# A change to a kernel

A Trainium2 kernel in raw Bass. Each change is traced through the code before it is run; then its result is given, and at the end why.

## The inputs

From the reference program:

~~~python
kernel_name = 'mk_dlrm_tower_d1_rec_r8_782db6'
~~~

The reference program's inputs, by name, type and shape:

~~~text
dense_ctx: float32 [2048, 16]
ids: int32 [2048, 32]
tbl_0: float32 [125000, 64]
tbl_1: float32 [1000, 64]
tbl_2: float32 [1000, 64]
tbl_3: float32 [1250, 64]
tbl_4: float32 [12500, 64]
tbl_5: float32 [1000, 64]
tbl_6: float32 [1250, 64]
tbl_7: float32 [12500, 64]
tbl_8: float32 [1250, 64]
tbl_9: float32 [1000, 64]
tbl_10: float32 [12500, 64]
tbl_11: float32 [1250, 64]
tbl_12: float32 [125000, 64]
tbl_13: float32 [125000, 64]
tbl_14: float32 [12500, 64]
tbl_15: float32 [12500, 64]
tbl_16: float32 [1000, 64]
tbl_17: float32 [12500, 64]
tbl_18: float32 [1000, 64]
tbl_19: float32 [1250, 64]
tbl_20: float32 [1000, 64]
tbl_21: float32 [12500, 64]
tbl_22: float32 [12500, 64]
tbl_23: float32 [1250, 64]
tbl_24: float32 [1000, 64]
tbl_25: float32 [1250, 64]
tbl_26: float32 [1000, 64]
tbl_27: float32 [1000, 64]
tbl_28: float32 [1000, 64]
tbl_29: float32 [1250, 64]
tbl_30: float32 [1000, 64]
tbl_31: float32 [1250, 64]
W_top1: float32 [544, 512]
b_top1: float32 [512]
W_top2: float32 [512, 256]
b_top2: float32 [256]
W_top3: float32 [256, 1]
L0_rec_kernels: float32 [496, 64, 64]
~~~

## The kernel

This version passes the check below.

~~~python
from contextlib import ExitStack
import concourse.bass as bass
from concourse import mybir
B, F, D = 2048, 32, 64
DENSE, H1, H2 = 16, 512, 256
P = 128
NQ = 4
QB = B // NQ
TILES = QB // P
STAGES = F // 2
GATHERS = 2 * TILES
GR = 4
PR = 7
MR = 3
def pair_index(i, j):
    return i * F - i * (i + 1) // 2 + j - i - 1
DOUBLES = []
FIRST = []
for _a in range(STAGES):
    FIRST.append(len(DOUBLES))
    DOUBLES += [(_a, _a, _m, _m) for _m in range(_a)]
    if _a % 2:
        DOUBLES.append((_a - 1, _a, _a - 1, _a))
ND = len(DOUBLES)
GROUP = 4
NG = ND // GROUP
QUADS = ND // 2
BATCH = [[("u", 2 * g), ("u", 2 * g + 1)] for g in range(NG)]
for _s, _g in enumerate((19, 22, 27, 29)):
    BATCH[_g].append(("s", _s))
BLOCK_ENDS = [1, 9, 17, 24, 31]
BLOCK_OF = [sum(g > e for e in BLOCK_ENDS) for g in range(NG)]
NB = len(BLOCK_ENDS)
ROW = {}
for _b in range(NB):
    _all = [x for g in range(NG) if BLOCK_OF[g] == _b for x in BATCH[g]]
    assert len(_all) <= 16
    for _n, _x in enumerate(_all):
        ROW[_x] = (_b, _n, len(_all))
DENSE_ROW = 16
SUMS_UPTO = [sum(1 for h in range(g + 1) for k, _ in BATCH[h] if k == "s") for g in range(NG)]
K_LOADS = [4, 4, 8] + [16] * 7
K_OF = [n for n, size in enumerate(K_LOADS) for _ in range(size)]
BEFORE, AFTER = {}, {}
def group_of_stage(q, a):
    return 14 + 32 * (q - 1) + 2 * a
for _a in range(STAGES):
    _g = 0 if _a < 3 else min(FIRST[_a] // GROUP - (_a > 5), (4 * _a - 7) // 3)
    BEFORE.setdefault((0, _g), []).append(("x", 0, _a))
for _q in range(1, NQ):
    for _n in range(H1 // P):
        AFTER.setdefault((_q, 1 + 2 * _n), []).append(("h1", _q - 1, _n))
    for _n in range(H2 // P):
        AFTER.setdefault((_q, 9 + 2 * _n), []).append(("h2", _q - 1, _n))
    AFTER.setdefault((_q, 13), []).append(("y", _q - 1, 0))
    for _a in range(STAGES):
        AFTER.setdefault(divmod(group_of_stage(_q, _a), NG), []).append(("x", _q, _a))
ORDER = [e for q in range(NQ) for g in range(NG) for e in BEFORE.get((q, g), []) + AFTER.get((q, g), [])]
PLACE = {e: n for n, e in enumerate(ORDER)}
def z_slot(q, b):
    return NB if b == 0 and q % 2 else b
def dlrm_tower(nc, ids, tables, kmat, dense_t, w1, b1, w2, b2, w3, out):
    fp32, i32 = mybir.dt.float32, mybir.dt.int32
    ALU = mybir.AluOpType
    ACT = mybir.ActivationFunctionType
    ctx = ExitStack()
    with ctx:
        def sb(name, shape, dt=fp32):
            return ctx.enter_context(nc.sbuf_tensor(name, shape, dt))
        def pb(name, shape, dt=fp32):
            return ctx.enter_context(nc.psum_tensor(name, shape, dt))
        def sem(name):
            return ctx.enter_context(nc.semaphore(name))
        k_sb = sb("k_sb", [P, ND, P])
        x_t = sb("x_t", [P, 2, STAGES, QB])
        gathered = sb("gathered", [P, GR, TILES, 2, D])
        prod = sb("prod", [P, PR, 2, QB])
        z_sb = sb("z_sb", [P, NB + 1, QB])
        w1_sb = sb("w1_sb", [P, NB, H1])
        w2_sb = sb("w2_sb", [P, H1 // P, H2])
        h1_sb = sb("h1_sb", [P, H1 // P, QB])
        h2_sb = sb("h2_sb", [P, H2 // P, QB])
        y_sb = sb("y_sb", [1, QB])
        idx = sb("idx", [P, NQ * F * TILES], i32)
        ident = sb("ident", [P, P])
        sel = sb("sel", [P, 62])
        b1_sb = sb("b1_sb", [P, H1 // P])
        b2_sb = sb("b2_sb", [P, H2 // P])
        w3_sb = sb("w3_sb", [P, H2 // P])
        m_ps = pb("m_ps", [P, MR, 2, QB])
        acc = pb("acc", [P, QB])
        tr = pb("tr", [P, QB])
        zeroed = sem("zeroed")
        consts_ready = sem("consts_ready")
        sel_zeroed = sem("sel_zeroed")
        idx_loaded = sem("idx_loaded")
        k_loaded = [sem(f"k_loaded{n}") for n in range(len(K_LOADS))]
        small_loaded = sem("small_loaded")
        weights_loaded = sem("weights_loaded")
        dense_loaded = sem("dense_loaded")
        stage_gathered = [sem(f"stage_gathered{r}") for r in range(GR)]
        tr_filled = sem("tr_filled")
        tr_kept = sem("tr_kept")
        unit_done = sem("unit_done")
        prod_ready = sem("prod_ready")
        reduced = sem("reduced")
        summed = sem("summed")
        z_kept = sem("z_kept")
        h1_summed = sem("h1_summed")
        h1_ready = sem("h1_ready")
        h2_summed = sem("h2_summed")
        h2_ready = sem("h2_ready")
        y_summed = sem("y_summed")
        y_ready = sem("y_ready")
        y_stored = sem("y_stored")
        LAST = NQ - 1
        def place(what, q, n):
            return PLACE[what, q, n] + 1
        block = ctx.enter_context(nc.Block())
        @block.gpsimd
        def _(pool):
            nc.gpsimd.memset(ident[:], 0.0).then_inc(zeroed, 1)
            pool.wait_ge(zeroed, 1)
            nc.gpsimd.affine_select(out=ident[:], in_=ident[:], compare_op=ALU.not_equal, fill=1.0,
                                    base=0, pattern=[[-1, P]], channel_multiplier=1).then_inc(consts_ready, 1)
            pool.wait_ge(idx_loaded, 16)
            for G in range(NQ * STAGES):
                q, a = divmod(G, STAGES)
                if G >= GR:
                    pool.wait_ge(tr_filled, place("x", *divmod(G - GR, STAGES)))
                for n in range(GATHERS):
                    t, f = divmod(n, 2)
                    if q:
                        pool.wait_ge(prod_ready, GROUP * (group_of_stage(q, a) - 3) + n)
                    col = ((q * STAGES + a) * 2 + f) * TILES + t
                    nc.gpsimd.indirect_dma_start(
                        out=gathered[:, G % GR, t, f, :], out_offset=None, in_=tables[2 * (STAGES - 1 - a) + f],
                        in_offset=bass.IndirectOffsetOnAxis(ap=idx[:, col:col + 1], axis=0),
                    ).then_inc(stage_gathered[G % GR], 16)
        @block.sync
        def _(sp):
            sp.dma_start(idx[:], ids).then_inc(idx_loaded, 16)
            at = 0
            for n, size in enumerate(K_LOADS):
                sp.dma_start(k_sb[:, at:at + size, :], kmat[:, at * P:(at + size) * P].rearrange("p (d n) -> p d n", n=P)).then_inc(k_loaded[n], 16)
                at += size
            sp.dma_start(b1_sb[:], b1).then_inc(small_loaded, 16)
            sp.dma_start(b2_sb[:], b2).then_inc(small_loaded, 16)
            sp.dma_start(w3_sb[:], w3).then_inc(small_loaded, 16)
            sp.dma_start(w1_sb[:], w1.rearrange("(k p) n -> p k n", p=P)).then_inc(weights_loaded, 16)
            sp.dma_start(w2_sb[:], w2.rearrange("(k p) n -> p k n", p=P)).then_inc(weights_loaded, 16)
            for q in range(NQ):
                sp.wait_ge(z_kept, q * NB + 1)
                sp.dma_start(z_sb[DENSE_ROW:DENSE_ROW + DENSE, z_slot(q, 0), :],
                             dense_t[:, q * QB:(q + 1) * QB]).then_inc(dense_loaded, 16)
                if q:
                    sp.wait_ge(tr_kept, place("y", q - 1, 0))
                    sp.dma_start(out[:, (q - 1) * QB:q * QB], y_sb[:]).then_inc(y_stored, 16)
            sp.wait_ge(y_ready, 1)
            sp.dma_start(out[:, LAST * QB:NQ * QB], y_sb[:]).then_inc(y_stored, 16)
            sp.wait_ge(y_stored, 16 * NQ)
        @block.scalar
        def _(act):
            def keep_x(q, a):
                act.wait_ge(tr_filled, place("x", q, a))
                if q >= 2 and a == 0:
                    act.wait_ge(prod_ready, (q - 1) * ND)
                    act.wait_ge(reduced, (q - 1) * QUADS)
                    act.wait_ge(summed, (q - 1) * 4)
                nc.scalar.activation(x_t[:, q % 2, a, :], tr[:], ACT.Copy).then_inc(tr_kept, 1)
            def keep_h1(q, n):
                act.wait_ge(tr_filled, place("h1", q, n))
                nc.scalar.activation(h1_sb[:, n, :], tr[:], ACT.Relu, bias=b1_sb[:, n:n + 1]).then_inc(tr_kept, 1)
            def keep_h2(q, n):
                act.wait_ge(tr_filled, place("h2", q, n))
                nc.scalar.activation(h2_sb[:, n, :], tr[:], ACT.Relu, bias=b2_sb[:, n:n + 1]).then_inc(tr_kept, 1)
            def keep_y(q):
                act.wait_ge(tr_filled, place("y", q, 0))
                if q:
                    act.wait_ge(y_stored, 16 * q)
                nc.scalar.activation(y_sb[:], tr[0:1, :], ACT.Copy).then_inc(tr_kept, 1)
            def keep(what, q, n):
                if what == "x":
                    keep_x(q, n)
                elif what == "h1":
                    keep_h1(q, n)
                elif what == "h2":
                    keep_h2(q, n)
                else:
                    keep_y(q)
            def keep_z(q, g):
                b = BLOCK_OF[g]
                act.wait_ge(reduced, q * QUADS + 2 * (g + 1))
                if SUMS_UPTO[g]:
                    act.wait_ge(summed, q * 4 + SUMS_UPTO[g])
                nc.scalar.activation(z_sb[:, z_slot(q, b), :], acc[:], ACT.Copy).then_inc(z_kept, 1)
            act.wait_ge(small_loaded, 48)
            for q in range(NQ):
                for g in range(NG):
                    for what in BEFORE.get((q, g), ()):
                        keep(*what)
                    if g - 1 in BLOCK_ENDS:
                        keep_z(q, g - 1)
                    if g == 0 and q:
                        keep_z(q - 1, NG - 1)
                    for what in AFTER.get((q, g), ()):
                        keep(*what)
            keep_z(LAST, NG - 1)
            for n in range(H1 // P):
                act.wait_ge(h1_summed, n + 1)
                nc.scalar.activation(h1_sb[:, n, :], m_ps[:, n // 2, n % 2, :], ACT.Relu,
                                     bias=b1_sb[:, n:n + 1]).then_inc(h1_ready, 1)
            for n in range(H2 // P):
                act.wait_ge(h2_summed, n + 1)
                nc.scalar.activation(h2_sb[:, n, :], m_ps[:, 2, n, :], ACT.Relu,
                                     bias=b2_sb[:, n:n + 1]).then_inc(h2_ready, 1)
            act.wait_ge(y_summed, 1)
            act.wait_ge(y_stored, 16 * LAST)
            nc.scalar.activation(y_sb[:], tr[0:1, :], ACT.Copy).then_inc(y_ready, 1)
        @block.vector
        def _(dve):
            nc.vector.memset(sel[:], 0.0).then_inc(sel_zeroed, 1)
            dve.wait_ge(sel_zeroed, 1)
            nc.vector.memset(sel[0:D, 30:31], 1.0).then_inc(consts_ready, 1)
            nc.vector.memset(sel[D:P, 31:32], 1.0).then_inc(consts_ready, 1)
            for q in range(NQ):
                for d in range(ND):
                    p, (_, _, u0, u1) = q * ND + d, DOUBLES[d]
                    dve.wait_ge(unit_done, p + 1)
                    if p >= PR:
                        dve.wait_ge(reduced, (p - PR) // 2 + 1)
                    if u0 == u1:
                        other = x_t[:, q % 2, u0, :].unsqueeze(1).to_broadcast([P, 2, QB])
                    else:
                        other = x_t[:, q % 2, u0:u1 + 1, :]
                    nc.vector.tensor_tensor(prod[:, p % PR, :, :], m_ps[:, p % MR, :, :], other, ALU.mult).then_inc(prod_ready, 1)
        @block.tensor
        def _(pe):
            pe.wait_ge(consts_ready, 3)
            def free_tr(what, q, n):
                if PLACE[what, q, n]:
                    pe.wait_ge(tr_kept, PLACE[what, q, n])
            def transpose(q, a):
                G = q * STAGES + a
                pe.wait_ge(stage_gathered[G % GR], (G // GR + 1) * GATHERS * 16)
                free_tr("x", q, a)
                for t in range(TILES):
                    last = nc.tensor.transpose(tr[:, t * P:(t + 1) * P],
                                               gathered[:, G % GR, t, :, :].rearrange("p f d -> p (f d)"), ident[:])
                last.then_inc(tr_filled, 1)
            def layer1(q, n, to, done):
                for b in range(NB):
                    last = nc.tensor.matmul(to, w1_sb[:, b, n * P:(n + 1) * P], z_sb[:, z_slot(q, b), :],
                                            start=(b == 0), stop=(b == NB - 1))
                last.then_inc(done, 1)
            def layer2(n, to, done):
                for c in range(H1 // P):
                    last = nc.tensor.matmul(to, w2_sb[:, c, n * P:(n + 1) * P], h1_sb[:, c, :],
                                            start=(c == 0), stop=(c == H1 // P - 1))
                last.then_inc(done, 1)
            def layer3(to, done):
                for c in range(H2 // P):
                    last = nc.tensor.matmul(to, w3_sb[:, c:c + 1], h2_sb[:, c, :],
                                            start=(c == 0), stop=(c == H2 // P - 1))
                last.then_inc(done, 1)
            def fill(what, q, n):
                if what == "x":
                    transpose(q, n)
                    return
                free_tr(what, q, n)
                if what == "h1":
                    if n == 0:
                        pe.wait_ge(weights_loaded, 32)
                        pe.wait_ge(z_kept, (q + 1) * NB)
                        pe.wait_ge(dense_loaded, 16 * (q + 1))
                    layer1(q, n, tr[:], tr_filled)
                elif what == "h2":
                    pe.wait_ge(tr_kept, place("h1", q, H1 // P - 1))
                    layer2(n, tr[:], tr_filled)
                else:
                    pe.wait_ge(tr_kept, place("h2", q, H2 // P - 1))
                    layer3(tr[0:1, :], tr_filled)
            def multiply(q, d):
                p, (a0, a1, _, _) = q * ND + d, DOUBLES[d]
                if q == 0:
                    pe.wait_ge(k_loaded[K_OF[d]], 16)
                if d == 0 or a1 != DOUBLES[d - 1][1]:
                    pe.wait_ge(tr_kept, place("x", q, a1))
                if p >= MR:
                    pe.wait_ge(prod_ready, p - MR + 1)
                nc.tensor.matmul(m_ps[:, p % MR, 0, :], k_sb[0:D, d, :], x_t[0:D, q % 2, a0, :], start=True, stop=True)
                nc.tensor.matmul(m_ps[:, p % MR, 1, :], k_sb[D:P, d, :], x_t[D:P, q % 2, a1, :],
                                 start=True, stop=True).then_inc(unit_done, 1)
            def reduce(q, g):
                if g == 0 or g - 1 in BLOCK_ENDS:
                    done = q * NB + BLOCK_OF[g]
                    if done:
                        pe.wait_ge(z_kept, done)
                for kind, n in BATCH[g]:
                    b, row, rows = ROW[kind, n]
                    if kind == "u":
                        pe.wait_ge(prod_ready, q * ND + 2 * n + 2)
                    else:
                        pe.wait_ge(tr_kept, place("x", q, 4 * n + 3))
                    for c in range(4):
                        data = prod[:, (q * ND + 2 * n + c // 2) % PR, c % 2, :] if kind == "u" else x_t[:, q % 2, 4 * n + c, :]
                        last = nc.tensor.matmul(acc[c * 32:c * 32 + 32, :], sel[:, 30 - 2 * row:62 - 2 * row], data,
                                                start=(row == 0), stop=(row == rows - 1))
                    last.then_inc(reduced if kind == "u" else summed, 1)
            for q in range(NQ):
                for g in range(NG):
                    for what in BEFORE.get((q, g), ()):
                        fill(*what)
                    for d in range(GROUP * g, GROUP * (g + 1)):
                        multiply(q, d)
                    if g:
                        reduce(q, g - 1)
                    elif q:
                        reduce(q - 1, NG - 1)
                    for what in AFTER.get((q, g), ()):
                        fill(*what)
            reduce(LAST, NG - 1)
            pe.wait_ge(dense_loaded, 16 * NQ)
            pe.wait_ge(z_kept, NQ * NB)
            for n in range(H1 // P):
                layer1(LAST, n, m_ps[:, n // 2, n % 2, :], h1_summed)
            pe.wait_ge(h1_ready, H1 // P)
            for n in range(H2 // P):
                layer2(n, m_ps[:, 2, n, :], h2_summed)
            pe.wait_ge(h2_ready, H2 // P)
            pe.wait_ge(tr_kept, len(ORDER))
            layer3(tr[0:1, :], y_summed)
def kernel(**inputs):
    import numpy as np
    import concourse.bacc as bacc
    from concourse.bass_utils import run_bass_kernel_spmd
    ids = np.asarray(inputs["ids"])
    k_in = np.asarray(inputs["L0_rec_kernels"])
    w1_in = np.asarray(inputs["W_top1"])
    ids_l = ids.reshape(NQ, TILES, P, STAGES, 2)[:, :, :, ::-1, :].transpose(2, 0, 3, 4, 1)
    k_l = np.zeros((P, ND, P), k_in.dtype)
    w1_l = np.zeros((NB, P, H1), w1_in.dtype)
    for d, (a0, a1, u0, u1) in enumerate(DOUBLES):
        b, row, _ = ROW["u", d // 2]
        for half, (a, u) in enumerate(((a0, u0), (a1, u1))):
            i = 2 * (STAGES - 1 - a) + half
            for t in range(2):
                j = 2 * (STAGES - 1 - u) + t
                if i == j or (u0 != u1 and t == half):
                    continue
                p = pair_index(min(i, j), max(i, j))
                k_l[half * D:half * D + D, d, t * D:t * D + D] = k_in[p] if i < j else k_in[p].T
                w1_l[b, 32 * ((d % 2) * 2 + half) + 2 * row + t] = w1_in[F + p]
    for a in range(STAGES):
        b, row, _ = ROW["s", a // 4]
        for t in range(2):
            w1_l[b, 32 * (a % 4) + 2 * row + t] = w1_in[2 * (STAGES - 1 - a) + t]
    w1_l[0, DENSE_ROW:DENSE_ROW + DENSE] = w1_in[w1_in.shape[0] - DENSE:]
    arrays = {
        "ids": np.ascontiguousarray(ids_l).reshape(P, NQ * F * TILES),
        "kmat": k_l.reshape(P, ND * P),
        "dense_t": np.ascontiguousarray(np.asarray(inputs["dense_ctx"]).T),
        "w1": w1_l.reshape(NB * P, H1),
        "b1": np.ascontiguousarray(np.asarray(inputs["b_top1"]).reshape(H1 // P, P).T),
        "w2": np.ascontiguousarray(inputs["W_top2"]),
        "b2": np.ascontiguousarray(np.asarray(inputs["b_top2"]).reshape(H2 // P, P).T),
        "w3": np.ascontiguousarray(np.asarray(inputs["W_top3"]).reshape(H2 // P, P).T),
    }
    for f in range(F):
        arrays[f"tbl_{f}"] = np.ascontiguousarray(inputs[f"tbl_{f}"])
    nc = bacc.Bacc("TRN2", target_bir_lowering=False, num_devices=1)
    aps = {name: nc.dram_tensor(f"in_{name}", a.shape, mybir.dt.from_np(a.dtype), kind="ExternalInput").ap()
           for name, a in arrays.items()}
    out = nc.dram_tensor("out_y", (1, B), mybir.dt.float32, kind="ExternalOutput").ap()
    dlrm_tower(nc, aps["ids"], [aps[f"tbl_{f}"] for f in range(F)], aps["kmat"], aps["dense_t"],
               aps["w1"], aps["b1"], aps["w2"], aps["b2"], aps["w3"], out)
    r = run_bass_kernel_spmd(nc, [{f"in_{n}": a for n, a in arrays.items()}], core_ids=[0])
    return np.asarray(r.results[0]["out_y"]).reshape(B, 1)
~~~

## The check

Each version is built for the chip and then run in the instruction-level simulator with its race detector on. The run must end, and the outputs must be finite and agree with the reference within bounds. A version can fail by a data race, a semaphore race, a deadlock, NaN or inf, wrong values, a read of memory that it has not written, or a refusal by the build. The simulator fills memory that was never written with NaN and refuses most reads of bytes that still belong to an earlier tile.

## Change 1, to the kernel above

~~~diff
--- before.py
+++ after.py
@@ -10,6 +10,7 @@
 STAGES = F // 2
 GATHERS = 2 * TILES
 GR = 4
+IN_FLIGHT = 4
 PR = 7
 MR = 3
 def pair_index(i, j):
@@ -25,20 +26,12 @@
 GROUP = 4
 NG = ND // GROUP
 QUADS = ND // 2
-BATCH = [[("u", 2 * g), ("u", 2 * g + 1)] for g in range(NG)]
-for _s, _g in enumerate((19, 22, 27, 29)):
-    BATCH[_g].append(("s", _s))
-BLOCK_ENDS = [1, 9, 17, 24, 31]
-BLOCK_OF = [sum(g > e for e in BLOCK_ENDS) for g in range(NG)]
-NB = len(BLOCK_ENDS)
-ROW = {}
-for _b in range(NB):
-    _all = [x for g in range(NG) if BLOCK_OF[g] == _b for x in BATCH[g]]
-    assert len(_all) <= 16
-    for _n, _x in enumerate(_all):
-        ROW[_x] = (_b, _n, len(_all))
-DENSE_ROW = 16
-SUMS_UPTO = [sum(1 for h in range(g + 1) for k, _ in BATCH[h] if k == "s") for g in range(NG)]
+GROUPS_OF_BLOCK = 8
+NB = NG // GROUPS_OF_BLOCK
+SUM_ROWS = F
+ZLAST = SUM_ROWS + DENSE
+def row_of(quad):
+    return quad // (2 * GROUPS_OF_BLOCK), quad % (2 * GROUPS_OF_BLOCK)
 K_LOADS = [4, 4, 8] + [16] * 7
 K_OF = [n for n, size in enumerate(K_LOADS) for _ in range(size)]
 BEFORE, AFTER = {}, {}
@@ -55,14 +48,15 @@
     AFTER.setdefault((_q, 13), []).append(("y", _q - 1, 0))
     for _a in range(STAGES):
         AFTER.setdefault(divmod(group_of_stage(_q, _a), NG), []).append(("x", _q, _a))
+    AFTER.setdefault((_q, 15), []).append(("s", _q, 0))
+AFTER.setdefault((0, NG - 1), []).append(("s", 0, 0))
 ORDER = [e for q in range(NQ) for g in range(NG) for e in BEFORE.get((q, g), []) + AFTER.get((q, g), [])]
 PLACE = {e: n for n, e in enumerate(ORDER)}
-def z_slot(q, b):
-    return NB if b == 0 and q % 2 else b
 def dlrm_tower(nc, ids, tables, kmat, dense_t, w1, b1, w2, b2, w3, out):
     fp32, i32 = mybir.dt.float32, mybir.dt.int32
     ALU = mybir.AluOpType
     ACT = mybir.ActivationFunctionType
+    AX = mybir.AxisListType
     ctx = ExitStack()
     with ctx:
         def sb(name, shape, dt=fp32):
@@ -76,7 +70,8 @@
         gathered = sb("gathered", [P, GR, TILES, 2, D])
         prod = sb("prod", [P, PR, 2, QB])
         z_sb = sb("z_sb", [P, NB + 1, QB])
-        w1_sb = sb("w1_sb", [P, NB, H1])
+        z_nat = sb("z_nat", [P, 2, TILES, SUM_ROWS])
+        w1_sb = sb("w1_sb", [P, NB + 1, H1])
         w2_sb = sb("w2_sb", [P, H1 // P, H2])
         h1_sb = sb("h1_sb", [P, H1 // P, QB])
         h2_sb = sb("h2_sb", [P, H2 // P, QB])
@@ -104,7 +99,7 @@
         unit_done = sem("unit_done")
         prod_ready = sem("prod_ready")
         reduced = sem("reduced")
-        summed = sem("summed")
+        x_summed = sem("x_summed")
         z_kept = sem("z_kept")
         h1_summed = sem("h1_summed")
         h1_ready = sem("h1_ready")
@@ -128,10 +123,15 @@
                 q, a = divmod(G, STAGES)
                 if G >= GR:
                     pool.wait_ge(tr_filled, place("x", *divmod(G - GR, STAGES)))
+                    pool.wait_ge(x_summed, G - GR + 1)
                 for n in range(GATHERS):
                     t, f = divmod(n, 2)
                     if q:
                         pool.wait_ge(prod_ready, GROUP * (group_of_stage(q, a) - 3) + n)
+                    before = G * GATHERS + n - IN_FLIGHT
+                    if before >= 0:
+                        ring, back = before // GATHERS % GR, before // GATHERS // GR
+                        pool.wait_ge(stage_gathered[ring], (back * GATHERS + before % GATHERS + 1) * 16)
                     col = ((q * STAGES + a) * 2 + f) * TILES + t
                     nc.gpsimd.indirect_dma_start(
                         out=gathered[:, G % GR, t, f, :], out_offset=None, in_=tables[2 * (STAGES - 1 - a) + f],
@@ -150,9 +150,9 @@
             sp.dma_start(w1_sb[:], w1.rearrange("(k p) n -> p k n", p=P)).then_inc(weights_loaded, 16)
             sp.dma_start(w2_sb[:], w2.rearrange("(k p) n -> p k n", p=P)).then_inc(weights_loaded, 16)
             for q in range(NQ):
-                sp.wait_ge(z_kept, q * NB + 1)
-                sp.dma_start(z_sb[DENSE_ROW:DENSE_ROW + DENSE, z_slot(q, 0), :],
-                             dense_t[:, q * QB:(q + 1) * QB]).then_inc(dense_loaded, 16)
+                if q:
+                    sp.wait_ge(tr_kept, place("h1", q - 1, H1 // P - 1))
+                sp.dma_start(z_sb[SUM_ROWS:ZLAST, NB, :], dense_t[:, q * QB:(q + 1) * QB]).then_inc(dense_loaded, 16)
                 if q:
                     sp.wait_ge(tr_kept, place("y", q - 1, 0))
                     sp.dma_start(out[:, (q - 1) * QB:q * QB], y_sb[:]).then_inc(y_stored, 16)
@@ -166,7 +166,6 @@
                 if q >= 2 and a == 0:
                     act.wait_ge(prod_ready, (q - 1) * ND)
                     act.wait_ge(reduced, (q - 1) * QUADS)
-                    act.wait_ge(summed, (q - 1) * 4)
                 nc.scalar.activation(x_t[:, q % 2, a, :], tr[:], ACT.Copy).then_inc(tr_kept, 1)
             def keep_h1(q, n):
                 act.wait_ge(tr_filled, place("h1", q, n))
@@ -179,33 +178,35 @@
                 if q:
                     act.wait_ge(y_stored, 16 * q)
                 nc.scalar.activation(y_sb[:], tr[0:1, :], ACT.Copy).then_inc(tr_kept, 1)
+            def keep_sums(q):
+                act.wait_ge(tr_filled, place("s", q, 0))
+                nc.scalar.activation(z_sb[0:SUM_ROWS, NB, :], tr[0:SUM_ROWS, :], ACT.Copy).then_inc(tr_kept, 1)
             def keep(what, q, n):
                 if what == "x":
                     keep_x(q, n)
+                elif what == "s":
+                    keep_sums(q)
                 elif what == "h1":
                     keep_h1(q, n)
                 elif what == "h2":
                     keep_h2(q, n)
                 else:
                     keep_y(q)
-            def keep_z(q, g):
-                b = BLOCK_OF[g]
-                act.wait_ge(reduced, q * QUADS + 2 * (g + 1))
-                if SUMS_UPTO[g]:
-                    act.wait_ge(summed, q * 4 + SUMS_UPTO[g])
-                nc.scalar.activation(z_sb[:, z_slot(q, b), :], acc[:], ACT.Copy).then_inc(z_kept, 1)
+            def keep_z(q, b):
+                act.wait_ge(reduced, q * QUADS + 2 * GROUPS_OF_BLOCK * (b + 1))
+                nc.scalar.activation(z_sb[:, b, :], acc[:], ACT.Copy).then_inc(z_kept, 1)
             act.wait_ge(small_loaded, 48)
             for q in range(NQ):
                 for g in range(NG):
                     for what in BEFORE.get((q, g), ()):
                         keep(*what)
-                    if g - 1 in BLOCK_ENDS:
-                        keep_z(q, g - 1)
+                    if g and g % GROUPS_OF_BLOCK == 0:
+                        keep_z(q, g // GROUPS_OF_BLOCK - 1)
                     if g == 0 and q:
-                        keep_z(q - 1, NG - 1)
+                        keep_z(q - 1, NB - 1)
                     for what in AFTER.get((q, g), ()):
                         keep(*what)
-            keep_z(LAST, NG - 1)
+            keep_z(LAST, NB - 1)
             for n in range(H1 // P):
                 act.wait_ge(h1_summed, n + 1)
                 nc.scalar.activation(h1_sb[:, n, :], m_ps[:, n // 2, n % 2, :], ACT.Relu,
@@ -223,17 +224,33 @@
             dve.wait_ge(sel_zeroed, 1)
             nc.vector.memset(sel[0:D, 30:31], 1.0).then_inc(consts_ready, 1)
             nc.vector.memset(sel[D:P, 31:32], 1.0).then_inc(consts_ready, 1)
+            def sum_x(q, a):
+                G = q * STAGES + a
+                dve.wait_ge(stage_gathered[G % GR], (G // GR + 1) * GATHERS * 16)
+                if q >= 2 and a == 0:
+                    dve.wait_ge(tr_filled, place("s", q - 2, 0))
+                nc.vector.tensor_reduce(z_nat[:, q % 2, :, 2 * a:2 * a + 2], gathered[:, G % GR, :, :, :],
+                                        axis=AX.X, op=ALU.add).then_inc(x_summed, 1)
+            def product(q, d):
+                p, (_, _, u0, u1) = q * ND + d, DOUBLES[d]
+                dve.wait_ge(unit_done, p + 1)
+                if p >= PR:
+                    dve.wait_ge(reduced, (p - PR) // 2 + 1)
+                if u0 == u1:
+                    other = x_t[:, q % 2, u0, :].unsqueeze(1).to_broadcast([P, 2, QB])
+                else:
+                    other = x_t[:, q % 2, u0:u1 + 1, :]
+                nc.vector.tensor_tensor(prod[:, p % PR, :, :], m_ps[:, p % MR, :, :], other, ALU.mult).then_inc(prod_ready, 1)
             for q in range(NQ):
-                for d in range(ND):
-                    p, (_, _, u0, u1) = q * ND + d, DOUBLES[d]
-                    dve.wait_ge(unit_done, p + 1)
-                    if p >= PR:
-                        dve.wait_ge(reduced, (p - PR) // 2 + 1)
-                    if u0 == u1:
-                        other = x_t[:, q % 2, u0, :].unsqueeze(1).to_broadcast([P, 2, QB])
-                    else:
-                        other = x_t[:, q % 2, u0:u1 + 1, :]
-                    nc.vector.tensor_tensor(prod[:, p % PR, :, :], m_ps[:, p % MR, :, :], other, ALU.mult).then_inc(prod_ready, 1)
+                for g in range(NG):
+                    for what, h, n in BEFORE.get((q, g), ()):
+                        if what == "x":
+                            sum_x(h, n)
+                    for d in range(GROUP * g, GROUP * (g + 1)):
+                        product(q, d)
+                    for what, h, n in AFTER.get((q, g), ()):
+                        if what == "x":
+                            sum_x(h, n)
         @block.tensor
         def _(pe):
             pe.wait_ge(consts_ready, 3)
@@ -248,10 +265,16 @@
                     last = nc.tensor.transpose(tr[:, t * P:(t + 1) * P],
                                                gathered[:, G % GR, t, :, :].rearrange("p f d -> p (f d)"), ident[:])
                 last.then_inc(tr_filled, 1)
-            def layer1(q, n, to, done):
+            def sums(q):
+                pe.wait_ge(x_summed, (q + 1) * STAGES)
+                for t in range(TILES):
+                    last = nc.tensor.transpose(tr[0:SUM_ROWS, t * P:(t + 1) * P], z_nat[:, q % 2, t, :], ident[:])
+                last.then_inc(tr_filled, 1)
+            def layer1(n, to, done):
+                nc.tensor.matmul(to, w1_sb[0:ZLAST, NB, n * P:(n + 1) * P], z_sb[0:ZLAST, NB, :], start=True, stop=False)
                 for b in range(NB):
-                    last = nc.tensor.matmul(to, w1_sb[:, b, n * P:(n + 1) * P], z_sb[:, z_slot(q, b), :],
-                                            start=(b == 0), stop=(b == NB - 1))
+                    last = nc.tensor.matmul(to, w1_sb[:, b, n * P:(n + 1) * P], z_sb[:, b, :],
+                                            start=False, stop=(b == NB - 1))
                 last.then_inc(done, 1)
             def layer2(n, to, done):
                 for c in range(H1 // P):
@@ -268,12 +291,14 @@
                     transpose(q, n)
                     return
                 free_tr(what, q, n)
-                if what == "h1":
+                if what == "s":
+                    sums(q)
+                elif what == "h1":
                     if n == 0:
                         pe.wait_ge(weights_loaded, 32)
                         pe.wait_ge(z_kept, (q + 1) * NB)
                         pe.wait_ge(dense_loaded, 16 * (q + 1))
-                    layer1(q, n, tr[:], tr_filled)
+                    layer1(n, tr[:], tr_filled)
                 elif what == "h2":
                     pe.wait_ge(tr_kept, place("h1", q, H1 // P - 1))
                     layer2(n, tr[:], tr_filled)
@@ -292,21 +317,16 @@
                 nc.tensor.matmul(m_ps[:, p % MR, 1, :], k_sb[D:P, d, :], x_t[D:P, q % 2, a1, :],
                                  start=True, stop=True).then_inc(unit_done, 1)
             def reduce(q, g):
-                if g == 0 or g - 1 in BLOCK_ENDS:
-                    done = q * NB + BLOCK_OF[g]
-                    if done:
-                        pe.wait_ge(z_kept, done)
-                for kind, n in BATCH[g]:
-                    b, row, rows = ROW[kind, n]
-                    if kind == "u":
-                        pe.wait_ge(prod_ready, q * ND + 2 * n + 2)
-                    else:
-                        pe.wait_ge(tr_kept, place("x", q, 4 * n + 3))
+                if g % GROUPS_OF_BLOCK == 0 and (q or g):
+                    pe.wait_ge(z_kept, q * NB + g // GROUPS_OF_BLOCK)
+                for n in (2 * g, 2 * g + 1):
+                    _, row = row_of(n)
+                    pe.wait_ge(prod_ready, q * ND + 2 * n + 2)
                     for c in range(4):
-                        data = prod[:, (q * ND + 2 * n + c // 2) % PR, c % 2, :] if kind == "u" else x_t[:, q % 2, 4 * n + c, :]
-                        last = nc.tensor.matmul(acc[c * 32:c * 32 + 32, :], sel[:, 30 - 2 * row:62 - 2 * row], data,
-                                                start=(row == 0), stop=(row == rows - 1))
-                    last.then_inc(reduced if kind == "u" else summed, 1)
+                        last = nc.tensor.matmul(acc[c * 32:c * 32 + 32, :], sel[:, 30 - 2 * row:62 - 2 * row],
+                                                prod[:, (q * ND + 2 * n + c // 2) % PR, c % 2, :],
+                                                start=(row == 0), stop=(row == 2 * GROUPS_OF_BLOCK - 1))
+                    last.then_inc(reduced, 1)
             for q in range(NQ):
                 for g in range(NG):
                     for what in BEFORE.get((q, g), ()):
@@ -323,7 +343,7 @@
             pe.wait_ge(dense_loaded, 16 * NQ)
             pe.wait_ge(z_kept, NQ * NB)
             for n in range(H1 // P):
-                layer1(LAST, n, m_ps[:, n // 2, n % 2, :], h1_summed)
+                layer1(n, m_ps[:, n // 2, n % 2, :], h1_summed)
             pe.wait_ge(h1_ready, H1 // P)
             for n in range(H2 // P):
                 layer2(n, m_ps[:, 2, n, :], h2_summed)
@@ -339,9 +359,9 @@
     w1_in = np.asarray(inputs["W_top1"])
     ids_l = ids.reshape(NQ, TILES, P, STAGES, 2)[:, :, :, ::-1, :].transpose(2, 0, 3, 4, 1)
     k_l = np.zeros((P, ND, P), k_in.dtype)
-    w1_l = np.zeros((NB, P, H1), w1_in.dtype)
+    w1_l = np.zeros((NB + 1, P, H1), w1_in.dtype)
     for d, (a0, a1, u0, u1) in enumerate(DOUBLES):
-        b, row, _ = ROW["u", d // 2]
+        b, row = row_of(d // 2)
         for half, (a, u) in enumerate(((a0, u0), (a1, u1))):
             i = 2 * (STAGES - 1 - a) + half
             for t in range(2):
@@ -351,16 +371,14 @@
                 p = pair_index(min(i, j), max(i, j))
                 k_l[half * D:half * D + D, d, t * D:t * D + D] = k_in[p] if i < j else k_in[p].T
                 w1_l[b, 32 * ((d % 2) * 2 + half) + 2 * row + t] = w1_in[F + p]
-    for a in range(STAGES):
-        b, row, _ = ROW["s", a // 4]
-        for t in range(2):
-            w1_l[b, 32 * (a % 4) + 2 * row + t] = w1_in[2 * (STAGES - 1 - a) + t]
-    w1_l[0, DENSE_ROW:DENSE_ROW + DENSE] = w1_in[w1_in.shape[0] - DENSE:]
+    for f in range(F):
+        w1_l[NB, F - 2 - 2 * (f // 2) + f % 2] = w1_in[f]
+    w1_l[NB, SUM_ROWS:ZLAST] = w1_in[w1_in.shape[0] - DENSE:]
     arrays = {
         "ids": np.ascontiguousarray(ids_l).reshape(P, NQ * F * TILES),
         "kmat": k_l.reshape(P, ND * P),
         "dense_t": np.ascontiguousarray(np.asarray(inputs["dense_ctx"]).T),
-        "w1": w1_l.reshape(NB * P, H1),
+        "w1": w1_l.reshape((NB + 1) * P, H1),
         "b1": np.ascontiguousarray(np.asarray(inputs["b_top1"]).reshape(H1 // P, P).T),
         "w2": np.ascontiguousarray(inputs["W_top2"]),
         "b2": np.ascontiguousarray(np.asarray(inputs["b_top2"]).reshape(H2 // P, P).T),
~~~

### Trace

1. Hunks in order.
- Constants: `IN_FLIGHT = 4` is added. `BATCH`, `ROW` and `z_slot` go, and `row_of`, `NB = NG // 8`, `SUM_ROWS = 32` and `ZLAST = 48` come in.
- `ORDER` gains an "s" fill of `tr` per quarter, at (0,31) and (q,15).
- SBUF: `z_nat` is new, `z_sb` and `w1_sb` are `[P, NB + 1, ...]`, and `x_summed` replaces `summed`.
- Pool: two new waits, on `x_summed` and on partial counts of `stage_gathered`.
- SP: the dense rows go to slot NB, partitions 32:48, with another guard.
- ACT: `keep_sums` is new, `keep_z` is simplified, and the `summed` waits are gone.
- DVE: `sum_x` reduces `gathered` into `z_nat`, interleaved with the products.
- PE: `sums` transposes `z_nat` into `tr`, `layer1` gets a 48-row first matmul, and `reduce` covers quads only.
- Host: the `w1_l` layout changes.

2. Sizes. ND = 120 + 8 = 128, so NG = 32, QUADS = 64 and NB = 4. `w1_sb` keeps 5 blocks. `z_sb` shrinks from 6 slots to 5 (2048 B less per partition), and `z_nat` adds 2·4·32·4 = 1024 B. PSUM is 6 + 1 + 1 = 8 banks, as before. Space closes.

3. Are the new operands legal and the values right? `gathered[:, slot, :, :, :]` is [128,4,2,64]. Reduced over X it gives [128,4,2], matching `z_nat[:, q%2, :, 2a:2a+2]`. `sums` turns [128,32] into `tr[0:32, 128 columns]`, all SBUF to PSUM on PE. The field of stage a, half t is f = 2(15-a)+t, and its weight row is 30 - 2(15-a) + t = 2a+t, which is the column `sum_x` writes. Dense weights lie at 32:48, as does the dense DMA. Quad rows reach 30+1 within each 32-row quadrant, and `sel[:, 0:32]` at row 15 is in bounds. The first `layer1` matmul has `start=True` over the whole bank and the rest accumulate. Values close.

4. Is `z_sb` slot 0 overwritten while `layer1(q-1)` reads it, now that the alternate slot is gone? ACT runs `keep_z(q, 0)` at g = 8. The last h1 keep is at AFTER (q,7) and waits on `tr_filled`, which `layer1` raises at its last matmul. ACT is strict FIFO, so this closes. Slot NB: `keep_sums(q)` is at g = 15 (or 31 for q = 0), after those reads, and the dense DMA waits `tr_kept` of h1(q-1,3). For the reader, `free_tr("h1", ...)` waits on every earlier keep, the "s" one included. In the tail, `z_kept` 16 comes from an ACT instruction behind `keep_sums(3)`.

5. `acc` handover. `reduce(q, g)` at g = 0, 8, 16, 24 waits `z_kept` q·4 + g//8. ACT issues those keeps at g = 8, 16, 24 and at the next g = 0, with `reduced` thresholds 16, 32, 48, 64 past q·64. The counts agree.

6. Partial waits. At G = 0, n = 4 the Pool waits `stage_gathered[0] >= 16` with gathers 0 to 3 in flight on that one semaphore. The Trainium skill's page on DMA warns that when DMAs in flight share a semaphore, a later DMA's early engine completions can fill the count of an earlier one. So this wait is weak as a statement that gather 0 landed. No data is read behind it: PE and DVE wait for all of a stage's increments. Whether the detector calls the wait ambiguous depends on how it orders one SWDGE queue, which the printed lines do not settle. It stays a possible semaphore race.

7. Does `x_summed >= G - GR + 1` prove that stage G-4 was summed? That holds only if DVE sums in the order of G. DVE follows `BEFORE` and `AFTER`. For quarter 0, the group is min(FIRST//4 - 1, (4a-7)//3):
- a = 12: FIRST 72, min(17, 13) = 13.
- a = 13: FIRST 84, min(20, 15) = 15.
- a = 14: 49//3 = 16.
- a = 15: 53//3 = 17.
`group_of_stage(1, 0)` = 14 and `group_of_stage(1, 1)` = 16, both in quarter 0. The DVE order is therefore G = 0..12, then 16 (after group 14), 13 (before 15), 14 (before 16), 17 (after 16), 15 (before 17). It is not the order of G.

8. Gather G = 17 uses slot 17 % 4 = 1, the slot of G = 13, and waits `x_summed >= 14`. The fourteenth increment comes from `sum_x(1, 0)`, that is G = 16. `sum_x(0, 13)` is the fifteenth, so this wait lets the gather go while stage 13 is still to be read from `gathered[:, 1, ...]`.

9. Does another wait cover it?
- `tr_filled, place("x", 0, 13)` proves that PE transposed stage 13. PE never waits for `sum_x(0, 13)` before that.
- `prod_ready` 4·(16-3)+n = 52..59. `sum_x(0, 13)` follows the product that makes the count 60, so even n = 7 does not order it.
- The `IN_FLIGHT` wait concerns only earlier gathers, which DVE's read does not gate.
Nothing orders the DMA writes of G = 17 after DVE's read of slot 1. The same holds at G = 18 for n = 0 to 4: `x_summed >= 15` is met by sum 13, with stage 14 in slot 2 unread, and `prod_ready` 60 to 64 comes no later than the count 64 that precedes `sum_x(0, 14)`. At G = 19, n = 0 needs 16 and 68. The sixteenth increment is sum 14 and stage 15 comes later, so that gather is open as well, while n ≥ 1 needs a product behind sum 15.

10. Could the interleave deadlock instead? `sum_x(1, 0)` needs gather 16, which needs `x_summed >= 13` (stages 0..12 are done) and `prod_ready` up to 51, while DVE has made 60. Gathers 13 to 15 need the sums of stages 9 to 11. In group g, product 4g+3 needs `reduced` 2g-1, which `reduce(g-1)` gives behind the multiplies of g, and multiply 4g+3 needs only product 4g. No cycle is found.

11. Later quarters: stages run by increasing a, two groups apart, so sum order equals G order from there, and x_summed = 32 at `sums(1)` is all 32 stages. `sums(0)` at (0,31) asks for 16 counts, but by then DVE may have passed some of quarter 1's sums (17 is ahead of 15). The sixteenth count is sum 14 and the seventeenth sum 17, so 16 does not prove stage 15. PE's `multiply` in group 31 waits on products far past group 17, behind `sum_x(0, 15)` on the same queue, so that read is covered.

12. Weighing. The unordered write of `gathered` slot 1 by G = 17 against DVE's `sum_x(0, 13)` exists on every schedule, because the count is taken in the wrong order. The shared-semaphore wait is met earlier, but whether it is a fault rests on the queue's treatment. The forecast is a data race on `gathered`, with a semaphore race as the rival outcome.

Verdict before the run: it fails with a data race (chance of passing: 10 in 100).

### Result

The version failed with a semaphore race.

~~~text
SemaphoreRace: Pool (I-72) waits for semaphore $117 stage_gathered0 >= 16, which can be met by Pool (I-60) (incremented it to 16) and also by Pool (I-69) (incremented it to 64): on hardware the wait may pass after either.
~~~

## Trying a fix

Step 6 found it: four gathers share `stage_gathered0`, so I-72's `>= 16` can be met by I-60, recorded at 16, or I-69, recorded at 64. The patch gives each gather in flight its own semaphore. Steps 7 to 9 and 11 show counts needing DVE's order; these are mended too.

~~~diff
--- before.py
+++ after.py
@@ -53,4 +53,5 @@
 ORDER = [e for q in range(NQ) for g in range(NG) for e in BEFORE.get((q, g), []) + AFTER.get((q, g), [])]
 PLACE = {e: n for n, e in enumerate(ORDER)}
+SUMMED = {e[1:]: n + 1 for n, e in enumerate(x for x in ORDER if x[0] == "x")}
 def dlrm_tower(nc, ids, tables, kmat, dense_t, w1, b1, w2, b2, w3, out):
     fp32, i32 = mybir.dt.float32, mybir.dt.int32
@@ -94,5 +95,5 @@
         weights_loaded = sem("weights_loaded")
         dense_loaded = sem("dense_loaded")
-        stage_gathered = [sem(f"stage_gathered{r}") for r in range(GR)]
+        stage_gathered = [sem(f"stage_gathered{r}") for r in range(IN_FLIGHT)]
         tr_filled = sem("tr_filled")
         tr_kept = sem("tr_kept")
@@ -124,5 +125,5 @@
                 if G >= GR:
                     pool.wait_ge(tr_filled, place("x", *divmod(G - GR, STAGES)))
-                    pool.wait_ge(x_summed, G - GR + 1)
+                    pool.wait_ge(x_summed, SUMMED[divmod(G - GR, STAGES)])
                 for n in range(GATHERS):
                     t, f = divmod(n, 2)
@@ -131,11 +132,10 @@
                     before = G * GATHERS + n - IN_FLIGHT
                     if before >= 0:
-                        ring, back = before // GATHERS % GR, before // GATHERS // GR
-                        pool.wait_ge(stage_gathered[ring], (back * GATHERS + before % GATHERS + 1) * 16)
+                        pool.wait_ge(stage_gathered[before % IN_FLIGHT], (before // IN_FLIGHT + 1) * 16)
                     col = ((q * STAGES + a) * 2 + f) * TILES + t
                     nc.gpsimd.indirect_dma_start(
                         out=gathered[:, G % GR, t, f, :], out_offset=None, in_=tables[2 * (STAGES - 1 - a) + f],
                         in_offset=bass.IndirectOffsetOnAxis(ap=idx[:, col:col + 1], axis=0),
-                    ).then_inc(stage_gathered[G % GR], 16)
+                    ).then_inc(stage_gathered[n % IN_FLIGHT], 16)
         @block.sync
         def _(sp):
@@ -227,5 +227,6 @@
             def sum_x(q, a):
                 G = q * STAGES + a
-                dve.wait_ge(stage_gathered[G % GR], (G // GR + 1) * GATHERS * 16)
+                for flight in stage_gathered:
+                    dve.wait_ge(flight, (G + 1) * GATHERS // IN_FLIGHT * 16)
                 if q >= 2 and a == 0:
                     dve.wait_ge(tr_filled, place("s", q - 2, 0))
@@ -260,5 +261,6 @@
             def transpose(q, a):
                 G = q * STAGES + a
-                pe.wait_ge(stage_gathered[G % GR], (G // GR + 1) * GATHERS * 16)
+                for flight in stage_gathered:
+                    pe.wait_ge(flight, (G + 1) * GATHERS // IN_FLIGHT * 16)
                 free_tr("x", q, a)
                 for t in range(TILES):
@@ -267,5 +269,5 @@
                 last.then_inc(tr_filled, 1)
             def sums(q):
-                pe.wait_ge(x_summed, (q + 1) * STAGES)
+                pe.wait_ge(x_summed, SUMMED[q, STAGES - 1])
                 for t in range(TILES):
                     last = nc.tensor.transpose(tr[0:SUM_ROWS, t * P:(t + 1) * P], z_nat[:, q % 2, t, :], ident[:])
~~~

Each semaphore now has one gather in flight: the Pool waits for its last count before reuse, so later increments follow the counted ones. A stage adds 32 to each, ending at 2048 as before. `SUMMED` makes G = 17 wait for 15 sums, G = 19 for 18, and `sums(0)` for 18. No cycle appears, since each awaited sum needs only earlier gathers. The rewritten `z_sb` and tail paths remain the main risk. Chance of passing: 85 in 100.

The patched version passed the check.

The pass confirms that the patched version meets the check; it was not run on a chip. The patch cures the shared count and keeps the limit of four gathers, giving up no part of the change. The `SUMMED` hunks were not tested alone: the race they address was traced, not reported by a run. Step 11 already found the read behind `sums(0)` covered, so its raised threshold may be added order only.

## Why change 1 failed

For a wait for at least a count of DMA completions, an uncounted increment is safe only if it is ordered after the wait or after the increments counted. The Trainium skill's DMA page shows why these were neither: the engines finish independently, so a later gather's parts can fill an earlier one's count.

Before the change, PE asked for the full 128 per use of a slot, and the slot's next gathers were issued behind `tr_filled`, which follows that count. No data is read on the strength of the partial wait, so an early pass merely issues a gather sooner.

The second fault has its own rule: a count raised by the compute instructions of an in-order engine proves how many of them have finished, in that engine's program order. `x_summed` stands for a given stage only through the stage's place in DVE's order. Here an early pass would let gathers overwrite rows that DVE had still to sum.

The trace in hindsight. Step 6 found the right wait and the right warning, then left it as "a possible semaphore race" that rests on "how it orders one SWDGE queue". One queue would not settle it: nothing orders DMAs across the engines over which a gather may be spread. That no data is read behind the wait bears on harm, not on whether different increments can meet it. Step 12 noted that this wait is met earlier, yet ranked it below the race at G = 17.

The recount in steps 7 to 9 holds. No run reported that second fault, since the failing run stopped at the first, and the patched version mends both at once.

To carry over. When a change adds a throttle on DMA completions, count how many DMAs on that semaphore may be in flight at the wait. A threshold below their full total is a semaphore race, even if no data depends on it, unless each increment left uncounted is ordered after the wait or after the counted increments.
